# A change to a kernel

A Trainium2 kernel in raw Bass. Each change is traced through the code before it is run; then its result is given, and at the end why.

## The inputs

From the reference program:

~~~python
kernel_name = 'mk_gnn_resnorm_d1_gnn_r8_8d9e11'
_drawn_inputs = setup_inputs
def setup_inputs(seed: int=0):
    np.random.seed(seed)
    _w = jnp.asarray
    def _rec_inputs():
        import jax
        import jax.numpy as jnp
        _gk = jax.random.key(seed)
        x = -0.000202 + 1 * jax.random.normal(jax.random.fold_in(_gk, 1), (6250, 256), jnp.float32)
        src = jax.random.randint(jax.random.fold_in(_gk, 2), (200000,), 0, 6250, jnp.int32)
        dst = jax.random.randint(jax.random.fold_in(_gk, 3), (200000,), 0, 6250, jnp.int32)
        _o = jnp.argsort(dst, stable=True)
        src = src[_o]
        dst = dst[_o]
        return (x, src, dst)
    x, src, dst = _rec_inputs()
    def _L0_gnn_setup():
        import jax, jax.numpy as jnp
        import numpy as np
        N_NODES = 3125
        N_EDGES = 50000
        D = 256
        key = jax.random.key(seed)
        k1, k2, k3, k4, k5 = jax.random.split(key, 5)
        feat = jax.random.normal(k1, (N_NODES, D), dtype=jnp.float32)
        src = jax.random.randint(k2, (N_EDGES,), 0, N_NODES, dtype=jnp.int32)
        dst = jax.random.randint(k3, (N_EDGES,), 0, N_NODES, dtype=jnp.int32)
        a = float(np.sqrt(6.0 / (D + D)))
        W1 = jax.random.uniform(k4, (D, D), minval=-a, maxval=a, dtype=jnp.float32)
        W2 = jax.random.uniform(k5, (D, D), minval=-a, maxval=a, dtype=jnp.float32)
        b = jnp.zeros((D,), dtype=jnp.float32)
        return {'feat': feat, 'W1': W1, 'W2': W2, 'b': b, 'src': src, 'dst': dst}
    _L0_gnn_all = _L0_gnn_setup()
    _L0_gnn_in = {k: v for k, v in _L0_gnn_all.items() if k in ('W1', 'W2', 'b')}
    del _L0_gnn_all
    return {'x': x, 'src': src, 'dst': dst, 'L0_gnn_W1': _L0_gnn_in['W1'], 'L0_gnn_W2': _L0_gnn_in['W2'], 'L0_gnn_b': _L0_gnn_in['b']}
def setup_inputs(seed=0):
    import zlib
    import numpy as np
    out = dict(_drawn_inputs(seed))
    spreads = {'L0_gnn_b': (0.0, 0.8)}
    factors = {'L0_gnn_W2': 5.306}
    for name, (base, spread) in spreads.items():
        noise = np.random.default_rng([zlib.crc32(name.encode()), seed]).standard_normal(out[name].shape)
        drawn = base * np.exp(spread * noise) if base else spread * noise
        out[name] = jnp.asarray(drawn.astype(out[name].dtype))
    for name, factor in factors.items():
        out[name] = (out[name] * factor).astype(out[name].dtype)
    return out
~~~

## The kernel

This version passes the check below. Parts that the changes do not touch are left out, as marked.

~~~python
from contextlib import ExitStack
import concourse.bass as bass
from concourse import mybir
F32 = mybir.dt.float32
F32R = mybir.dt.float32r
BF16 = mybir.dt.bfloat16
I32 = mybir.dt.int32
F16 = mybir.dt.float16
ALU = mybir.AluOpType
ACT = mybir.ActivationFunctionType
AX_X = mybir.AxisListType.X
P = 128
TILES = 8
UNIT = 2
RING = 7
QUARTERS = 4
W = 48
NEAR = 3
LAG = 2
GATHER_BLOCKS = 16
# ... lines 21 to 27 left out
HALVES = 2
# ... lines 29 to 32 left out
HT = 16
# ... lines 34 to 41 left out
KEYS_AT = 22
TURN_STEP = 2
LAST_SOONER = 3
HOT_WINDOWS = 2
HOT_RING = 3
PAIR_RING = 4
# ... lines 48 to 54 stand in the diff
    BLOCKS = -(-N // P)
    BG = GATHER_BLOCKS
    BD = BLOCKS - BG
    ROWS_LAST = N - (BLOCKS - 1) * P
    HIST_GROUPS = -(-E // (P * HT))
    GROUPS = BG * QUARTERS + 1
    TT = HIST_GROUPS * HT
    GT = -(-(GROUPS + 1) // QUARTERS) * QUARTERS * TILES
    WN = LISTS_W * LIST_N
    WT = LISTS_W
    WB = P // WN
    HT2 = HOT_WINDOWS * WT
    BATCHES = BD * WB // HOT_WINDOWS
    LISTS_B = WB * WT
    SETS = -(-BLOCKS * LISTS_B // P)
    GSETS = BG * LISTS_B // P
    DSETS = SETS - GSETS
    ND0 = BG * P
# ... lines 73 to 75 left out
    assert BG * LISTS_B % P == 0 and TAB >= BD * LISTS_B and LKEYS % 2 == 0 and LKEYS <= P
    assert WB % HOT_WINDOWS == 0 and TILES % UNIT == 0
    ROW_CHUNKS = starts.shape[1]
# ... lines 79 to 81 left out
    assert SET_N & (SET_N - 1) == 0
    assert src_t.shape == (P, TT) and GT * P <= E
    y_dram = nc.dram_tensor("y_parts", [BLOCKS * P, PARTS * D], BF16, kind="Internal").ap()
    ctx = ExitStack()
    with ctx:
        def sb(name, shape, dt):
            return ctx.enter_context(nc.sbuf_tensor(name, shape, dt))
        def sem(name):
            return ctx.enter_context(nc.semaphore(name))
        ident = sb("ident", [P, P], F32)
# ... lines 92 to 98 left out
        w1_sb = sb("w1_sb", [P, H, D], F32)
        w2_sb = sb("w2_sb", [P, H, D], F32)
# ... lines 101 to 107 left out
        rs = sb("rs", [P, BLOCKS], F32)
# ... lines 109 to 130 left out
        def sbt(name, shape, dt):
            return tables.enter_context(nc.sbuf_tensor(name, shape, dt))
# ... lines 133 to 148 left out
        yp = sb("yp", [P, BLOCKS, HALVES * D], F32R)
# ... lines 150 to 158 left out
        STORED = [16 * sum(1 + (c >= CHUNKS - PARTED) for c in range(i, CHUNKS, STAGE)) for i in range(STAGE)]
        def pair_up(Q):
            nc.scalar.copy(pairs[:, Q % PAIR_RING, :, :, :],
                           tab[:, :, Q * HT2:(Q + 1) * HT2].unsqueeze(3).to_broadcast([P, 2, HT2, 2])
                           ).then_inc(s_pairs, 1)
        def place_hots(Q, k):
            cols, hots = ((LKEYS, key_hot), (P, lo_hot))[k]
            last = nc.vector.tensor_tensor(
                hots[:, Q % HOT_RING, :, :].rearrange("p t (c two) -> p t c two", two=2),
                iota_bps[:, 0:cols].rearrange("p (c two) -> p c two", two=2).unsqueeze(1)
                .to_broadcast([P, HT2, cols // 2, 2]),
                pairs[:, Q % PAIR_RING, k, :, :].unsqueeze(2).to_broadcast([P, HT2, cols // 2, 2]),
# ... lines 171 to 174 left out
        with ph1:
            def sb1(name, shape, dt):
# ... lines 177 to 229 left out
            with nc.Block() as block:
                @block.sync
                def _(sp):
                    sp.dma_start(starts_i[:, :], starts[:, :]).then_inc(s_starts, 16)
                    sp.dma_start(src_i[:, :], src_t[:, :]).then_inc(s_src, 16)
                    sp.dma_start(dst_f[:, :], dst_t[:, 0:GT]).then_inc(s_dst, 16)
                    sp.dma_start(xs[:, 0:BLOCKS - 1, :],
                                 x[0:(BLOCKS - 1) * P, :].rearrange("(c p) d -> p c d", p=P)).then_inc(s_x, 16)
                    sp.wait_ge(s_pad, 1)
                    sp.dma_start(xs[0:ROWS_LAST, BLOCKS - 1, :], x[(BLOCKS - 1) * P:N, :]).then_inc(s_x, 16)
                    sp.dma_start(w1_sb[:, :, :], w1.rearrange("(h p) d -> p h d", p=P)).then_inc(s_w, 16)
                    sp.dma_start(w2_sb[:, :, :], w2.rearrange("(h p) d -> p h d", p=P)).then_inc(s_w, 16)
# ... lines 242 to 247 left out
                    for c in range(CHUNKS - PARTED):
                        sp.wait_ge(s_p2, c + 1)
                        store(c, 0, PARTS * D)
                    for c in range(CHUNKS - PARTED, CHUNKS):
                        sp.wait_ge(s_p1, c + 1)
                        store(c, 0, 2 * D)
                    for c in range(CHUNKS - PARTED, CHUNKS):
                        sp.wait_ge(s_p2, c + 1)
                        store(c, 2 * D, PARTS * D)
                    sp.wait_ge(s_w, 48)
                @block.gpsimd
                def _(pool):
# ... lines 260 to 299 left out
                    for i, g in enumerate(pooled):
                        pool.wait_ge(s_pairs1, 2 * (sum(g * HT >= t1 for _, t1 in PAIR_PARTS) + 1))
# ... lines 302 to 310 left out
                def _(dve):
# ... lines 312 to 349 left out
                    def factor_hots(g):
                        part = sum(g * HT >= t1 for _, t1 in PAIR_PARTS)
                        dve.wait_ge(s_pairs1, 2 * (part + 1))
                        at = slice(g * HT, (g + 1) * HT)
# ... lines 354 to 385 left out
                    def list_keys():
# ... lines 387 to 392 left out
                        nc.vector.scalar_tensor_tensor(out=wkey[:, GSETS:, 1, :], in0=wkey[:, GSETS:, 1, :],
                                                       scalar=float(BLOCKS), in1=wbits[:, 1, :, :],
                                                       op0=ALU.mult, op1=ALU.add).then_inc(s_wkey, 1)
# ... lines 396 to 416 left out
                    nc.vector.tensor_tensor(rs[:, :], rs[:, :], rtmp[:, :], ALU.mult).then_inc(s_rs, 1)
# ... lines 418 to 452 left out
                def _(act):
# ... lines 454 to 463 left out
                    def steps(i):
# ... lines 465 to 470 left out
                        else:
# ... lines 472 to 474 left out
                            for t in range(HT):
                                last = nc.scalar.activation(hi_step[:, k % 2, t, :], iota_b[:, 0:HI_COLS], ACT.Sign,
                                                            bias=half_hi[:, g * HT + t:g * HT + t + 1])
                        last.then_inc(s_step, 1)
                    def list_table(b):
# ... lines 480 to 482 left out
                        nc.scalar.copy(into, wt_ps[:, b % 2, 0:m * P]).then_inc(s_wtc, 1)
                    def coverage():
                        act.wait_ge(s_tables, 1)
                        act.wait_ge(s_limits, 1)
                        nc.scalar.activation(minus_i[:, :], ident[:, :], ACT.Copy, scale=-1.0).then_inc(s_identr, 1)
                        nc.scalar.copy(ident_r[:, :], ident[:, :]).then_inc(s_identr, 1)
                        nc.scalar.activation(offset[:, :], rel[:, 0:GROUPS * TILES, 0], ACT.Square, bias=limits[:, 0:1]
                                             ).then_inc(s_square, 1)
                        nc.scalar.activation(side[:, :], dst_f[:, 0:GROUPS * TILES], ACT.Sign, scale=-1.0,
                                             bias=limits[:, 2:3], accum_out=met[:, 0:1]).then_inc(s_met, 1)
                        act.wait_ge(s_square, 1)
                        act.wait_ge(s_met, 1)
                        nc.scalar.activation(side[:, :], offset[:, :], ACT.Sign, scale=-1.0, bias=limits[:, 1:2],
                                             accum_out=met[:, 1:2]).then_inc(s_met, 1)
                    for i in range(len(stepped)):
                        if i == len(stepped) // 2:
                            coverage()
                        if i == kept_by[0] - 1:
                            act.wait_ge(s_lowbits, 1)
                            nc.scalar.copy(wkey[:, GSETS:, 0, :], wbits[:, 0, :, :]).then_inc(s_lowf, 1)
# ... lines 503 to 507 left out
                    nc.scalar.copy(step_sums[:, :], step_ps[0:LO_COLS, 0:2 * BLOCKS]).then_inc(s_stepsum, 1)
# ... lines 509 to 517 left out
                    def first_part(c):
# ... lines 519 to 522 left out
                        nc.scalar.copy(stage[:, c % STAGE, 0:b1 - b0, 0:D], yp[:, b0:b1, 0:D].bitcast(F32)
                                       ).then_inc(s_p0, 1)
                    def middle_part(c):
                        b0, b1 = X_CHUNKS[c]
                        act.wait_ge(s_r, c + 1)
                        nc.scalar.copy(stage[:, c % STAGE, 0:b1 - b0, D:2 * D], rest_ps[:, c % 2, 0:b1 - b0, :]
# ... lines 529 to 546 left out
                def _(pe):
                    pe.wait_ge(s_iota, 1)
                    for c in range(ROW_CHUNKS):
                        pe.wait_ge(s_below, sum(c >= c1 for _, c1 in BELOW_PARTS) + 1)
# ... lines 551 to 574 left out
                    def turn_lists(b):
# ... lines 576 to 582 left out
                        for i in range(m):
                            into = wt_ps[:, b % 2, i * P:(i + 1) * P]
                            if k == 1:
                                last = nc.tensor.transpose(into, wkey[:, s + i, 0, :], ident[:, :])
                            else:
                                nc.tensor.matmul(into, wkey[:, s + i, 1, :], ident[:, :] if s >= GSETS else ident_b[:, :],
                                                 start=True, stop=False)
                                last = nc.tensor.matmul(into, thr[:, s + i:s + i + 1].to_broadcast([P, P]), ident_b[:, :],
# ... lines 591 to 606 left out
                    def remainder(c):
                        b0, b1 = X_CHUNKS[c]
                        by_vector = sum(k <= c for k in FIRST_BY_VECTOR)
# ... lines 610 to 618 left out
                        for b in range(b0, b1, 2):
                            to = min(b + 2, b1)
                            into = rest_ps[:, c % 2, b - b0:to - b0, :]
                            for half in range(HALVES):
# ... lines 623 to 630 left out
        with ph2:
            def sb2(name, shape, dt):
                return ph2.enter_context(nc.sbuf_tensor(name, shape, dt))
            def ps2(name, shape, dt=F32):
                return ph2.enter_context(nc.psum_tensor(name, shape, dt))
            sb2("early_room", [P, PAIR_RING * 2 * HT2 * 2 + HOT_RING * HT2 * (P + LKEYS)], BF16)
            hot = sb2("hot", [P, 2, TILES, W], BF16)
# ... lines 638 to 650 stand in the diff
            stats = sb2("stats", [P, 2, 6], F32)
            mv = sb2("mv", [P, 2, 2], F32)
            veps = sb2("veps", [P, 2], F32)
            std = sb2("std", [P, 2], F32)
            rstd = sb2("rstd", [P, 2], F32)
            counts = sb2("counts", [P, 2, BLOCKS, P], F32R)
# ... lines 657 to 662 stand in the diff
            emb_ps = ps2("emb_ps", [P, 512])
            s_zero = sem("s_zero")
            s_rows = [sem(f"s_rows{q}") for q in range(RING)]
            s_hot = sem("s_hot")
            s_used = sem("s_used")
            s_acc = sem("s_acc")
# ... lines 669 to 685 stand in the diff
            DENSE = 1
            WINDOWS = BD * WB
            PRODUCTS = (BD + 1) * WB
            PIECES = 26
# ... lines 690 to 695 stand in the diff
                return slots[g]
            def last_group(j):
                return min(j * QUARTERS, GROUPS) - 1
# ... lines 699 to 714 stand in the diff
            acc_at = {group_slot(g) + ACC_AFTER: g for g in range(GROUPS)}
            ends = sorted([((d + 2) * WB, DENSE, d) for d in range(BD)] + [(gathered_from(b), 0, b) for b in range(BG)])
            assert all(b[0] - a[0] >= WB // 2 for a, b in zip(ends, ends[1:])) and ends[-1][0] + 16 < ALL
            ends[-1] = (ends[-1][0] - LAST_SOONER,) + ends[-1][1:]
            end_at = {at: n for n, (at, _, _) in enumerate(ends)}
            end_of = {(k, b): n for n, (_, k, b) in enumerate(ends)}
            def ends_due(u, after):
                return [end_at[u - after]] if u - after in end_at else []
            def node_block(n):
                _, k, b = ends[n]
                return b + BG if k == DENSE else b
            couples = sorted((end_of[k, b], k, tuple(range(b, min(b + 2, count))))
                             for k, count in ((0, BG), (DENSE, BD)) for b in range(0, count, 2))
            assert all(at >= i for i, (at, _, _) in enumerate(couples))
            TALLY = len(couples)
            FLAG = TALLY + 1
            def rows_in(n):
                return ROWS_LAST if node_block(n) == BLOCKS - 1 else P
            with nc.Block() as block:
                @block.sync
# ... lines 735 to 740 stand in the diff
                    for n in range(len(ends)):
                        at, m = node_block(n) * P, rows_in(n)
                        sp.wait_ge(s_o, n + 1)
                        sp.dma_start(out[at:at + m, :], emb[0:m, n % 2, :]).then_inc(s_out[n % 2], 16)
                        if n + 2 < len(ends):
                            load(n + 2)
                    for k in range(2):
                        sp.wait_ge(s_out[k], 16 * len(range(k, len(ends), 2)))
                @block.gpsimd
                def _(pool):
                    def gathers(k):
# ... lines 752 to 754 left out
                        for t in range(UNIT):
                            at = k * UNIT + t
                            nc.gpsimd.indirect_dma_start(
                                out=y_rows[:, k % RING, t, :], out_offset=None, in_=y_dram[:, :],
                                in_offset=bass.IndirectOffsetOnAxis(ap=idx_tab[:, at:at + 1], axis=0)
                            ).then_inc(s_rows[k % RING], 16)
                    nc.gpsimd.memset(gT[:, :, :], 0.0)
# ... lines 762 to 765 left out
                    for k in range(GROUPS * UNITS):
                        gathers(k)
                @block.scalar
                def _(act):
                    def keep_counts(u):
                        c, i = divmod(u, WB)
                        act.wait_ge(s_win, u + 1)
                        if i == 0 and c == 1:
                            for slot in range(STAGE):
                                act.wait_ge(s_ystore[slot], STORED[slot])
                        if i == 0 and c >= 2:
                            act.wait_ge(s_dense, c - 1)
# ... lines 778 to 809 stand in the diff
                        nc.scalar.activation(nrm[:, e:e + 1], ss[:, e:e + 1], ACT.Sqrt).then_inc(s_norm, 1)
                    def row_std(n):
                        e = n % 2
                        act.wait_ge(s_var, n + 1)
                        nc.scalar.activation(std[:, e:e + 1], veps[:, e:e + 1], ACT.Sqrt).then_inc(s_std, 1)
                    for u in range(ALL):
                        if u % HOT_WINDOWS == 0 and u < WINDOWS:
                            for w in range(u, u + HOT_WINDOWS):
                                keep_counts(w)
                            Q = u // HOT_WINDOWS + PAIR_RING
# ... lines 820 to 833 stand in the diff
                            row_std(n)
                @block.tensor
                def _(pe):
                    def group(g):
# ... lines 838 to 846 stand in the diff
                            for h in range(H):
                                for t in range(UNIT):
                                    for m in range(PARTS):
                                        of = m * D + h * P
                                        last = nc.tensor.matmul(grp_ps[:, h * W:(h + 1) * W],
                                                                y_rows[:, k % RING, t, of:of + P],
# ... lines 853 to 857 left out
                    def window(u):
                        i, Q = u % WB, u // HOT_WINDOWS
                        if u % HOT_WINDOWS == 0:
# ... lines 861 to 863 left out
                        for t in range(WT):
                            of = (u % HOT_WINDOWS) * WT + t
                            last = nc.tensor.matmul(win_ps[:, i % 2, t * LKEYS:(t + 1) * LKEYS],
                                                    lo_hot[:, Q % HOT_RING, of, :],
                                                    key_hot[:, Q % HOT_RING, of, :], start=True, stop=True)
                        last.then_inc(s_win, 1)
                    def product(u):
                        c, i = u // WB - 1, u % WB
# ... lines 872 to 899 stand in the diff
                        if n >= 1:
                            pe.wait_ge(s_emb, n)
                        if n < TALLY:
                            pe.wait_ge(s_mask, n + 1)
                            for j, _ in enumerate(couples[n][2]):
                                for i, sign in enumerate((ones_b, minus_b)):
# ... lines 906 to 911 left out
                        for i, w in enumerate((w1_sb, w2_sb)):
                            for h in range(H):
                                last = nc.tensor.matmul(emb_ps[:, 0:D], uvT[:, i * H + h, :], w[:, h, :],
                                                        start=(i == 0 and h == 0), stop=(i == 1 and h == H - 1))
                        last.then_inc(s_prod, 1)
                    for u in range(ALL):
                        if u in group_at:
                            group(group_at[u])
                        if u % HOT_WINDOWS == 0 and u < WINDOWS:
                            for w in range(u, u + HOT_WINDOWS):
# ... lines 922 to 933 stand in the diff
                    def one_hots(g):
                        if g >= 2:
                            dve.wait_ge(s_used, (g - 1) * UNITS)
                        nc.vector.tensor_tensor(
                            hot[:, g % 2, :, :].rearrange("p t (c two) -> p t c two", two=2),
                            iota_ps[:, 0:W].rearrange("p (c two) -> p c two", two=2).unsqueeze(1)
                            .to_broadcast([P, TILES, W // 2, 2]),
                            rel[:, g * TILES:(g + 1) * TILES, :].unsqueeze(2).to_broadcast([P, TILES, W // 2, 2]),
                            ALU.is_equal).then_inc(s_hot, 1)
                    def accumulate(g):
# ... lines 944 to 947 left out
                        dve.wait_ge(s_used, (g + 1) * UNITS)
                        if g >= 1:
                            dve.wait_ge(s_acc, g)
                        if j >= 1:
                            dve.wait_ge(s_near, j)
                        at = gT[:, (j % 2) * H:(j % 2) * H + H, bass.ds(base, W)]
# ... lines 954 to 961 stand in the diff
                        nc.vector.tensor_copy(gT[:, new, 0:keep], gT[:, old, P:P + keep])
                        nc.vector.memset(gT[:, new, keep:], 0.0).then_inc(s_near, 1)
                    links = [0]
                    def link(ins):
                        links[0] += 1
                        ins.then_inc(s_v, 1)
# ... lines 968 to 994 stand in the diff
                        _, k, blocks = couples[n]
                        keys = tab[:, 0, :] if k == DENSE else tab_g
                        for j, b in enumerate(blocks):
                            last = nc.vector.tensor_tensor(
                                masks[:, j, :, :, :],
                                keys[:, b * LISTS_B:(b + 1) * LISTS_B].unsqueeze(1).unsqueeze(3)
                                .to_broadcast([P, 2, LISTS_B, LIST_N]),
                                steps_at[:, :, :].unsqueeze(2).to_broadcast([P, 2, LISTS_B, LIST_N]), ALU.is_ge)
                        last.then_inc(s_mask, 1)
                    def in_degrees(n):
                        if n < TALLY:
                            _, k, blocks = couples[n]
                            at = slice(blocks[0] + BG, blocks[-1] + BG + 1) if k == DENSE else slice(blocks[0], blocks[-1] + 1)
                            nc.vector.tensor_copy(degrees[:, at], emb_ps[:, D:D + len(blocks)])
                            link(nc.vector.tensor_scalar(has[:, at], emb_ps[:, D:D + len(blocks)], 0.0, None, ALU.is_gt))
                        if n == TALLY:
                            nc.vector.reduce_sum(tally[:, 0:1], degrees[:, :], axis=AX_X)
                            nc.vector.reduce_sum(tally[:, 1:2], degrees[:, BG:], axis=AX_X)
                            link(nc.vector.tensor_tensor(tally[:, 2:3], met[:, 0:1], met[:, 1:2], ALU.add))
                            link(nc.vector.scalar_tensor_tensor(out=tally[:, 2:3], in0=tally[:, 2:3], scalar=0.5,
                                                                in1=tally[:, 0:1], op0=ALU.mult, op1=ALU.add))
                            nc.vector.tensor_tensor(edges[:, :], tally[:, 2:3], tally[:, 1:2], ALU.add).then_inc(s_tally, 1)
                        if n == FLAG:
                            nc.vector.tensor_scalar(general[0:1, :], emb_ps[0:1, D:D + 1], reached[0:1, 0:1],
                                                    float(2 * E + GROUPS), ALU.add, ALU.not_equal).then_inc(s_flag, 1)
                    def embed(n):
                        e, at = n % 2, node_block(n)
                        dve.wait_ge(s_prod, n + 1)
# ... lines 1023 to 1025 left out
                        link(nc.vector.scalar_tensor_tensor(out=emb[:, e, :], in0=emb_ps[:, 0:D], scalar=has[:, at:at + 1],
                                                            in1=bias_sb[:, :], op0=ALU.mult, op1=ALU.add))
                        nc.vector.scalar_tensor_tensor(out=emb[:, e, :], in0=emb[:, e, :], scalar=0.01,
                                                       in1=emb[:, e, :], op0=ALU.mult, op1=ALU.max).then_inc(s_emb, 1)
                    def residual(n):
# ... lines 1031 to 1034 left out
                        link(nc.vector.scalar_tensor_tensor(out=emb[:, e, :], in0=emb[:, e, :], scalar=inv[:, e:e + 1],
                                                            in1=xb[:, e, :], op0=ALU.mult, op1=ALU.add))
                        link(nc.vector.bn_stats(stats[:, e, :], emb[:, e, :]))
                        nc.vector.nop(nofuse=True)
                        link(nc.vector.bn_aggr(mv[:, e, :], stats[:, e, :]))
                        nc.vector.tensor_scalar(veps[:, e:e + 1], mv[:, e, 1:2], 1e-5, None, ALU.add).then_inc(s_var, 1)
                    def layer_norm(n):
# ... lines 1042 to 1044 left out
                        nc.vector.tensor_scalar(emb[:, e, :], emb[:, e, :], mv[:, e, 0:1], rstd[:, e:e + 1],
                                                ALU.subtract, ALU.mult).then_inc(s_o, 1)
                    for u in range(ALL):
                        if u < WINDOWS and u // HOT_WINDOWS + 2 < BATCHES:
                            Q, k = u // HOT_WINDOWS + 2, u % HOT_WINDOWS
                            if k == 0 and u >= HOT_WINDOWS:
                                dve.wait_ge(s_win, u)
                            dve.wait_ge(s_pairs, Q + 1)
                            place_hots(Q, k)
                        if u in hot_at:
                            one_hots(hot_at[u])
                        for n in ends_due(u, SUMS_AFTER):
# ... lines 1057 to 1062 stand in the diff
                            if g % QUARTERS == 0:
                                move_on(g // QUARTERS)
                            if g == GROUPS:
                                move_on(BG + 1)
                        for n in ends_due(u, 10):
                            embed(n)
                        for n in ends_due(u, 13):
                            residual(n)
                        for n in ends_due(u, 16):
# ... lines 1072 to 1074 left out
        with ph3:
            def sb3(name, shape, dt):
                return ph3.enter_context(nc.sbuf_tensor(name, shape, dt))
            def ps3(name, shape):
                return ph3.enter_context(nc.psum_tensor(name, shape, F32))
# ... lines 1080 to 1085 left out
            assert PASSES * SPAN == BLOCKS
# ... lines 1087 to 1098 left out
            p_uvT = sb3("p_uvT", [P, 2 * H, P], F32)
# ... lines 1100 to 1137 left out
            with nc.Block() as block:
                @block.sync
                def _(sp):
                    with when_general(nc.sync):
                        sp.wait_ge(q_pad, 1)
                        sp.dma_start(p_src[0:LISTS, :], src.rearrange("(q e) -> q e", e=EDGES)).then_inc(q_edges, 16)
                        sp.dma_start(p_dsti[0:LISTS, :], dst.rearrange("(q e) -> q e", e=EDGES)).then_inc(q_edges, 16)
                        sp.wait_ge(q_edges, 32)
                        def stores(p):
                            for i in range(SPAN):
                                at = p * (SPAN * P) + i * P
                                n = rows_of(p, i)
                                sp.dma_start(p_x[0:n, :], x[bass.ds(at, n), :]).then_inc(q_x, 16)
                                sp.wait_ge(q_out, p * SPAN + (i + 1))
                                sp.dma_start(out[bass.ds(at, n), :], p_out[0:n, :]).then_inc(q_done, 16)
                                sp.wait_ge(q_done, (p * SPAN + (i + 1)) * 16)
                                sp.sem_inc(q_stored, 1)
                        sp.sem_inc(q_stored, 1)
                        run_passes(nc.sync, stores)
                @block.gpsimd
                def _(pool):
                    with when_general(nc.gpsimd):
# ... lines 1160 to 1165 left out
                        def gathers(turn, n, slot, t):
# ... lines 1167 to 1170 left out
                            for k in range(BATCH):
                                nc.gpsimd.indirect_dma_start(
                                    out=p_rows[:, slot, k, :], out_offset=None, in_=y_dram[:, :],
                                    in_offset=bass.IndirectOffsetOnAxis(ap=p_rownum[:, slot, k:k + 1], axis=0)
                                ).then_inc(q_rows[slot], 16)
                        run_passes(nc.gpsimd, lambda p: run_batches(nc.gpsimd, p, gathers))
                @block.scalar
                def _(act):
                    with when_general(nc.scalar):
                        act.wait_ge(q_edges, 32)
                        def numbers(turn, n, slot, t):
                            act.wait_ge(q_batch, n + 1)
                            nc.scalar.copy(p_rownum[:, slot, :],
                                           p_src[:, bass.ds(t * (SLOTS * BATCH) + slot * BATCH, BATCH)]
                                           ).then_inc(q_num, 1)
                        def ends(p):
# ... lines 1187 to 1201 left out
                def _(pe):
                    with when_general(nc.tensor):
                        def batch(turn, n, slot, t):
                            pe.wait_ge(q_rows[slot], turn * (16 * BATCH) + 16 * BATCH)
                            pe.wait_ge(q_hot, n + 1)
                            for k in range(BATCH):
                                for i in range(SPAN):
                                    lhsT = p_hot[:, slot % 2, k, i * P:(i + 1) * P]
                                    for m in range(PARTS):
                                        nc.tensor.matmul(sum_ps[:, i, 0:D], lhsT, p_rows[:, slot, k, m * D:(m + 1) * D],
# ... lines 1212 to 1215 left out
                        def blocks(p):
# ... lines 1217 to 1225 left out
                            for i in range(SPAN):
                                n = p * SPAN + i
                                pe.wait_ge(q_uv, n + 1)
                                for a in range(2):
                                    for h in range(H):
                                        last = nc.tensor.transpose(turn_ps[:, (a * H + h) * P:(a * H + h + 1) * P],
                                                                   p_uv[:, a, h * P:(h + 1) * P], ident[:, :])
                                last.then_inc(q_turned, 1)
                                pe.wait_ge(q_uvT, n + 1)
                                for a, w in enumerate((w1_sb, w2_sb)):
                                    for h in range(H):
                                        last = nc.tensor.matmul(sum_ps[:, i, 0:D], p_uvT[:, a * H + h, :], w[:, h, :],
                                                                start=(a == 0 and h == 0), stop=(a == 1 and h == H - 1))
# ... lines 1239 to 1241 left out
                        run_passes(nc.tensor, blocks)
                @block.vector
                def _(dve):
                    with when_general(nc.vector):
                        def one_hots(turn, n, slot, t):
                            dve.wait_ge(q_batch, n + (SLOTS - 1))
                            for k in range(BATCH):
                                last = nc.vector.tensor_scalar(
                                    p_hot[:, slot % 2, k, :], p_iota[:, :],
                                    p_dst[:, bass.ds(t * (SLOTS * BATCH) + (slot * BATCH + k), 1)], None, ALU.is_equal)
                            last.then_inc(q_hot, 1)
                        def link(ins, n, at):
                            ins.then_inc(q_v, 1)
                            dve.wait_ge(q_v, n * LINKS3 + at)
                        def ends(p):
                            run_batches(nc.vector, p, one_hots)
                            dve.wait_ge(q_sums, p + 1)
                            for i in range(SPAN):
# ... lines 1260 to 1262 left out
                                for a, op in enumerate((ALU.add, ALU.mult)):
                                    last = nc.vector.scalar_tensor_tensor(
                                        out=p_uv[:, a, :], in0=sum_ps[:, i, 0:D], scalar=rs[:, bass.ds(n, 1)],
                                        in1=p_x[:, :], op0=ALU.mult, op1=op)
                                last.then_inc(q_uv, 1)
                                dve.wait_ge(q_prod, n + 1)
                                link(nc.vector.scalar_tensor_tensor(
                                    out=p_emb[:, :], in0=sum_ps[:, i, 0:D], scalar=p_has[:, :], in1=bias_sb[:, :],
                                    op0=ALU.mult, op1=ALU.add), n, 1)
                                nc.vector.scalar_tensor_tensor(
                                    out=p_emb[:, :], in0=p_emb[:, :], scalar=0.01, in1=p_emb[:, :],
                                    op0=ALU.mult, op1=ALU.max).then_inc(q_emb, 1)
# ... lines 1275 to 1277 left out
                                link(nc.vector.scalar_tensor_tensor(
                                    out=p_y[:, :], in0=p_emb[:, :], scalar=p_inv[:, :], in1=p_x[:, :],
                                    op0=ALU.mult, op1=ALU.add), n, 4)
# ... lines 1281 to 1283 left out
                                nc.vector.tensor_scalar(p_veps[:, :], p_mv[:, 1:2], 1e-5, None,
                                                        ALU.add).then_inc(q_var, 1)
# ... lines 1286 to 1288 left out
                                nc.vector.tensor_scalar(p_out[:, :], p_y[:, :], p_mv[:, 0:1], p_rstd[:, :],
                                                        ALU.subtract, ALU.mult).then_inc(q_out, 1)
# ... lines 1291 to 1301 left out
                        run_passes(nc.vector, ends)
_INS = ['x', 'src', 'dst', 'L0_gnn_W1', 'L0_gnn_W2', 'L0_gnn_b']
def kernel(**inputs):
    import numpy as _np
# ... lines 1306 to 1310 left out
    for name in _INS:
        a = _np.ascontiguousarray(inputs[name])
        arrays[f"in_{name}_dram"] = a
        args.append(nc.dram_tensor(f"in_{name}_dram", a.shape, _mybir.dt.from_np(a.dtype), kind="ExternalInput").ap())
    edges = {k: _np.asarray(inputs[k]) for k in ('src', 'dst')}
    E = edges['src'].shape[0]
    rows = -(-E // LIST_STEP)
    tiles = -(-E // (P * HT)) * HT
    padded = {k: _np.pad(v, (0, tiles * P - E), constant_values=PAD_ID) for k, v in edges.items()}
    cols = -(-rows // P)
    words = {'src': padded['src'], 'dst': padded['dst'].astype(_np.float32).view(_np.int32)}
# ... lines 1322 to 1330 stand in the diff
    shape = tuple(inputs['x'].shape)
    args.append(nc.dram_tensor("out_0_dram", shape, _mybir.dt.float32, kind="ExternalOutput").ap())
    build(nc, *args)
    r = _run(nc, [arrays], core_ids=[0])
    return r.results[0]["out_0_dram"]
~~~

## The check

Each version is built for the chip and then run in the instruction-level simulator with its race detector on. The run must end, and the outputs must be finite and agree with the reference within bounds. A version can fail by a data race, a semaphore race, a deadlock, NaN or inf, wrong values, a read of memory that it has not written, or a refusal by the build. The simulator fills memory that was never written with NaN and refuses most reads of bytes that still belong to an earlier tile.

## Change 1, to the kernel above

~~~diff
--- before.py
+++ after.py
@@ -48,7 +48,7 @@
 SPAN = 7
 BATCH = 4
 SLOTS = 8
-def build(nc, x, src, dst, w1, w2, bias, src_t, dst_t, starts, spans, out):
+def build(nc, x, src, dst, w1, w2, bias, src_t, dst_t, x_t, starts, spans, out):
     N, D = x.shape
     E = src.shape[0]
     H = D // P
@@ -638,13 +638,13 @@
             masks = sb2("masks", [P, 2, 2, LISTS_B, LIST_N], BF16)
             tally = sb2("tally", [P, 3], F32)
             edges = sb2("edges", [P, 1], F32)
-            gb = sb2("gb", [P, H, P], F32)
             xb = sb2("xb", [P, 2, D], F32)
+            xT = sb2("xT", [P, 2, H, P], F32)
             low_sum = sb2("low_sum", [P, D], F32)
-            uv = sb2("uv", [P, 2, D], F32)
+            total = sb2("total", [P, D], F32)
+            totalT = total[:, :].rearrange("p (h n) -> p h n", n=P)
             uvT = sb2("uvT", [P, 2 * H, P], F32)
             emb = sb2("emb", [P, 2, D], F32)
-            squares = gb[:, 0, :].bitcast(BF16)
             ss = sb2("ss", [P, 2], F32)
             nrm = sb2("nrm", [P, 2], F32)
             inv = sb2("inv", [P, 2], F32)
@@ -657,6 +657,7 @@
             y_rows = sb2("y_rows", [P, RING, UNIT, PARTS * D], BF16)
             gT = sb2("gT", [P, 2 * H, NEAR * P + W], F32)
             grp_ps = ps2("grp_ps", [P, 512])
+            squares = grp_ps[:, D:2 * D]
             win_ps = ps2("win_ps", [P, 2, 512])
             g_ps = ps2("g_ps", [P, 2, 512])
             uvT_ps = ps2("uvT_ps", [P, 512])
@@ -669,17 +670,14 @@
             s_win = sem("s_win")
             s_cnt = sem("s_cnt")
             s_dense = sem("s_dense")
-            s_lowsum = sem("s_lowsum"); s_whole = sem("s_whole")
-            s_gb = sem("s_gb")
+            s_lowsum = sem("s_lowsum")
             s_near = sem("s_near")
-            s_g0 = sem("s_g0")
-            s_uv = sem("s_uv"); s_uvT = sem("s_uvT"); s_uvc = sem("s_uvc"); s_prod = sem("s_prod")
+            s_total = sem("s_total"); s_uvT = sem("s_uvT"); s_uvc = sem("s_uvc"); s_prod = sem("s_prod")
             s_emb = sem("s_emb"); s_sq = sem("s_sq"); s_norm = sem("s_norm"); s_v = sem("s_v")
             s_var = sem("s_var"); s_std = sem("s_std"); s_o = sem("s_o")
             s_mask = sem("s_mask"); s_tally = sem("s_tally"); s_flag = sem("s_flag")
             s_xb = [sem("s_xb0"), sem("s_xb1")]
             s_out = [sem("s_out0"), sem("s_out1")]
-            GAT = 192
             CW = H * W
             UNITS = TILES // UNIT
             SPLIT = [BLOCKS * i // WB for i in range(WB + 1)]
@@ -690,6 +688,8 @@
             ALL = PRODUCTS + PIECES
             ACC_AFTER = 3
             SUMS_AFTER = 4
+            FACTORS_AFTER = 6
+            WEIGHTS_AFTER = 8
             slots = [FIRST_SLOT + g * SLOTS_A_GROUP[0] // SLOTS_A_GROUP[1] for g in range(GROUPS)]
             slots = [slot + slot % HOT_WINDOWS for slot in slots]
             def group_slot(g):
@@ -699,16 +699,7 @@
             def gathered_from(b):
                 at = group_slot(last_group(b + LAG)) + ACC_AFTER
                 return at + (WB // 2 - at) % WB
-            for b in range(BG):
-                at = gathered_from(b)
-                for g in range(GROUPS):
-                    if at <= slots[g] < at + SUMS_AFTER + 2:
-                        slots[g] = at + SUMS_AFTER + 2
-                    if g >= 1:
-                        slots[g] = max(slots[g], slots[g - 1] + 2 * HOT_WINDOWS)
             assert all(b > a for a, b in zip(slots, slots[1:]))
-            gathered_at = [gathered_from(b) for b in range(BG)]
-            assert not any(at <= slot < at + SUMS_AFTER + 2 for at in gathered_at for slot in slots)
             assert not any(slot % HOT_WINDOWS for slot in slots)
             group_at = {group_slot(g): g for g in range(GROUPS)}
             hot_at = {(group_slot(g - 1) + 1 if g else 0): g for g in range(GROUPS)}
@@ -735,6 +726,8 @@
                 def _(sp):
                     def load(n):
                         at, m = node_block(n) * P, rows_in(n)
+                        sp.dma_start(xT[:, n % 2, :, :], x_t[at:at + P, :].rearrange("p (h n) -> p h n", n=P)
+                                     ).then_inc(s_xb[n % 2], 16)
                         sp.dma_start(xb[0:m, n % 2, :], x[at:at + m, :]).then_inc(s_xb[n % 2], 16)
                     load(0)
                     load(1)
@@ -778,32 +771,17 @@
                         nc.scalar.copy(counts[:, c % 2, :, i * WN:(i + 1) * WN],
                                        win_ps[:, i % 2, 0:KEYS].rearrange("p (d s) -> p s d", s=BLOCKS)
                                        ).then_inc(s_cnt, 1)
-                    def block_sums(b):
-                        j = b + LAG
-                        act.wait_ge(s_near, j)
-                        if b >= 1:
-                            act.wait_ge(s_g0, b)
-                        nc.scalar.copy(gb[:, :, :], gT[:, (j % 2) * H:(j % 2) * H + H, 0:P]).then_inc(s_gb, 1)
                     def low_sums(n):
                         _, _, b = ends[n]
                         at = node_block(n)
                         act.wait_ge(s_dense, b + 1)
                         if b >= 1:
-                            act.wait_ge(s_whole, b)
+                            act.wait_ge(s_total, end_of[DENSE, b - 1] + 1)
                         nc.scalar.activation(low_sum[:, :], g_ps[:, b % 2, D:HALVES * D], ACT.Copy,
                                              scale=rs[:, at:at + 1]).then_inc(s_lowsum, 1)
-                    def copy_uvT(n):
-                        act.wait_ge(s_uvT, n + 1)
-                        if n >= 1:
-                            act.wait_ge(s_prod, n)
-                        nc.scalar.copy(uvT[:, :, :], uvT_ps[:, :].rearrange("p (h n) -> p h n", n=P)
-                                       ).then_inc(s_uvc, 1)
                     def row_norm(n):
                         e = n % 2
                         act.wait_ge(s_emb, n + 1)
-                        read = sum(ends[end_of[0, b]][0] <= ends[n][0] + 10 for b in range(BG))
-                        if read:
-                            act.wait_ge(s_g0, read)
                         nc.scalar.activation(squares, emb[:, e, :], ACT.Square, accum_out=ss[:, e:e + 1]
                                              ).then_inc(s_sq, 1)
                         act.wait_ge(s_sq, n + 1)
@@ -820,14 +798,9 @@
                             if Q < BATCHES:
                                 act.wait_ge(s_lo, Q - PAIR_RING + 1)
                                 pair_up(Q)
-                        for n in ends_due(u, 0):
-                            if ends[n][1] != DENSE:
-                                block_sums(ends[n][2])
                         for n in ends_due(u, 1):
                             if ends[n][1] == DENSE:
                                 low_sums(n)
-                        for n in ends_due(u, 6):
-                            copy_uvT(n)
                         for n in ends_due(u, 10):
                             row_norm(n)
                         for n in ends_due(u, 13):
@@ -838,9 +811,6 @@
                         pe.wait_ge(s_hot, g + 1)
                         if g >= 1:
                             pe.wait_ge(s_acc, g)
-                        read = [end_of[0, b] for b in range(BG) if gathered_at[b] < slots[g]]
-                        if read:
-                            pe.wait_ge(s_uv, read[-1] + 1)
                         for q in range(UNITS):
                             k = g * UNITS + q
                             pe.wait_ge(s_rows[k % RING], (k // RING + 1) * (16 * UNIT))
@@ -872,28 +842,25 @@
                         if i == 0:
                             pe.wait_ge(s_cnt, (c + 1) * WB)
                             if c >= 2:
-                                pe.wait_ge(s_uv, end_of[DENSE, c - 2] + 1)
+                                pe.wait_ge(s_total, end_of[DENSE, c - 2] + 1)
                         for s in range(SPLIT[i], SPLIT[i + 1]):
                             last = nc.tensor.matmul(g_ps[:, c % 2, :], counts[:, c % 2, s, :], yp[:, s, :],
                                                     start=(s == 0), stop=(s == BLOCKS - 1))
                         if i == WB - 1:
                             last.then_inc(s_dense, 1)
-                    def turn_sums(b):
-                        pe.wait_ge(s_gb, b + 1)
-                        if b >= 1:
-                            pe.wait_ge(s_uv, end_of[0, b - 1] + 1)
-                        pe.wait_ge(s_acc, sum(slot <= gathered_at[b] for slot in slots))
-                        for h in range(H):
-                            last = nc.tensor.transpose(grp_ps[:, GAT + h * P:GAT + (h + 1) * P], gb[:, h, :], ident[:, :])
-                        last.then_inc(s_g0, 1)
-                    def turn_uv(n):
-                        pe.wait_ge(s_uv, n + 1)
+                    def turn_total(n):
+                        _, k, _ = ends[n]
                         if n >= 1:
                             pe.wait_ge(s_uvc, n)
-                        for i in range(2):
+                        if k == DENSE:
+                            pe.wait_ge(s_total, n + 1)
                             for h in range(H):
-                                last = nc.tensor.transpose(uvT_ps[:, (i * H + h) * P:(i * H + h + 1) * P],
-                                                           uv[:, i, h * P:(h + 1) * P], ident[:, :])
+                                last = nc.tensor.transpose(uvT_ps[:, h * P:(h + 1) * P], total[:, h * P:(h + 1) * P],
+                                                           ident[:, :])
+                        else:
+                            at = node_block(n)
+                            last = nc.tensor.matmul(uvT_ps[:, D:D + P], rs[:, at:at + 1].to_broadcast([P, P]),
+                                                    ident[:, :], start=True, stop=True)
                         last.then_inc(s_uvT, 1)
                     def weights(n):
                         pe.wait_ge(s_uvc, n + 1)
@@ -922,12 +889,9 @@
                                 window(w)
                         if WB <= u < PRODUCTS:
                             product(u)
-                        for n in ends_due(u, 1):
-                            if ends[n][1] != DENSE:
-                                turn_sums(ends[n][2])
-                        for n in ends_due(u, 5):
-                            turn_uv(n)
-                        for n in ends_due(u, 7):
+                        for n in ends_due(u, SUMS_AFTER + 1):
+                            turn_total(n)
+                        for n in ends_due(u, WEIGHTS_AFTER):
                             weights(n)
                 @block.vector
                 def _(dve):
@@ -954,8 +918,6 @@
                         nc.vector.tensor_tensor(at, at, grp_ps[:, 0:CW].rearrange("p (h w) -> p h w", h=H),
                                                 ALU.add).then_inc(s_acc, 1)
                     def move_on(j):
-                        if j > LAG + 1:
-                            dve.wait_ge(s_gb, j - 1 - LAG)
                         dve.wait_ge(s_acc, last_group(j) + 1)
                         keep = (NEAR - 1) * P + W
                         new, old = slice((j % 2) * H, (j % 2) * H + H), slice(((j + 1) % 2) * H, ((j + 1) % 2) * H + H)
@@ -968,27 +930,31 @@
                         dve.wait_ge(s_v, links[0])
                     def sums(n):
                         _, k, b = ends[n]
-                        e, at = n % 2, node_block(n)
+                        at = node_block(n)
                         if k == DENSE:
                             dve.wait_ge(s_lowsum, b + 1)
+                            nc.vector.scalar_tensor_tensor(out=total[:, :], in0=g_ps[:, b % 2, 0:D],
+                                                           scalar=rs[:, at:at + 1], in1=low_sum[:, :],
+                                                           op0=ALU.mult, op1=ALU.add).then_inc(s_total, 1)
+                    def factors(n):
+                        _, k, b = ends[n]
+                        e = n % 2
+                        dve.wait_ge(s_uvT, n + 1)
+                        if k == DENSE:
+                            sumT = uvT_ps[:, 0:D].rearrange("p (h n) -> p h n", n=P)
                         else:
-                            dve.wait_ge(s_g0, b + 1)
-                        dve.wait_ge(s_xb[e], (n // 2 + 1) * 16)
+                            j = b + LAG
+                            dve.wait_ge(s_near, j)
+                            sumT = totalT
+                            nc.vector.tensor_tensor(sumT, gT[:, (j % 2) * H:(j % 2) * H + H, 0:P],
+                                                    uvT_ps[:, D:D + P].unsqueeze(1).to_broadcast([P, H, P]),
+                                                    ALU.mult).then_inc(s_total, 1)
+                            dve.wait_ge(s_total, n + 1)
+                        dve.wait_ge(s_xb[e], (n // 2 + 1) * 32)
                         if n >= 1:
-                            dve.wait_ge(s_uvT, n)
-                        if k == DENSE:
-                            nc.vector.scalar_tensor_tensor(out=uv[:, 1, :], in0=g_ps[:, b % 2, 0:D],
-                                                           scalar=rs[:, at:at + 1], in1=low_sum[:, :],
-                                                           op0=ALU.mult, op1=ALU.add).then_inc(s_whole, 1)
-                            dve.wait_ge(s_whole, b + 1)
-                            nc.vector.tensor_tensor(uv[:, 0, :], uv[:, 1, :], xb[:, e, :], ALU.add)
-                            nc.vector.tensor_tensor(uv[:, 1, :], uv[:, 1, :], xb[:, e, :], ALU.mult).then_inc(s_uv, 1)
-                        else:
-                            g_in = grp_ps[:, GAT:GAT + D]
-                            nc.vector.scalar_tensor_tensor(out=uv[:, 0, :], in0=g_in, scalar=rs[:, at:at + 1],
-                                                           in1=xb[:, e, :], op0=ALU.mult, op1=ALU.add)
-                            nc.vector.scalar_tensor_tensor(out=uv[:, 1, :], in0=g_in, scalar=rs[:, at:at + 1],
-                                                           in1=xb[:, e, :], op0=ALU.mult, op1=ALU.mult).then_inc(s_uv, 1)
+                            dve.wait_ge(s_prod, n)
+                        nc.vector.tensor_tensor(uvT[:, 0:H, :], sumT, xT[:, e, :, :], ALU.add)
+                        nc.vector.tensor_tensor(uvT[:, H:2 * H, :], sumT, xT[:, e, :, :], ALU.mult).then_inc(s_uvc, 1)
                     def list_masks(n):
                         if n >= 1:
                             dve.wait_ge(s_prod, n)
@@ -1057,6 +1023,8 @@
                             sums(n)
                             if n < TALLY:
                                 list_masks(n)
+                        for n in ends_due(u, FACTORS_AFTER):
+                            factors(n)
                         if u in acc_at:
                             accumulate(acc_at[u])
                             g = acc_at[u] + 1
@@ -1322,9 +1290,13 @@
     spans = _np.stack([_np.lib.stride_tricks.sliding_window_view(words[k], P)[:rows * LIST_STEP:LIST_STEP]
                        for k in ('src', 'dst')], axis=1).reshape(rows, 2 * P)
     starts = _np.pad(edges['dst'][::LIST_STEP], (0, cols * P - rows), constant_values=PAD_ID).reshape(P, cols)
+    x = _np.asarray(inputs['x'])
+    blocks = -(-x.shape[0] // P)
+    x_t = _np.pad(x, ((0, blocks * P - x.shape[0]), (0, 0))).reshape(blocks, P, -1, P).transpose(0, 3, 2, 1
+                                                                                     ).reshape(blocks * P, -1)
     for name, a in (('src_t', padded['src'].reshape(tiles, P).T),
                     ('dst_t', padded['dst'].reshape(tiles, P).T.astype(_np.float32)),
-                    ('starts', starts), ('spans', spans)):
+                    ('x_t', x_t), ('starts', starts), ('spans', spans)):
         a = _np.ascontiguousarray(a)
         arrays[f"in_{name}_dram"] = a
         args.append(nc.dram_tensor(f"in_{name}_dram", a.shape, _mybir.dt.from_np(a.dtype), kind="ExternalInput").ap())
~~~

### Trace

1. Hunks, in order.
- `build` takes `x_t`.
- SBUF: `gb`, `uv` go; `xT` [P,2,H,P] F32 and `total` [P,D] F32 (view `totalT`) come.
- `squares` moves from `gb` (SBUF, bf16) to `grp_ps[:, D:2 * D]` (PSUM, F32).
- Semaphores: `s_whole`, `s_gb`, `s_g0`, `s_uv` go; `s_total` comes; `GAT` goes.
- `FACTORS_AFTER` = 6, `WEIGHTS_AFTER` = 8. The loop and assert that kept group slots away from gathered ends go.
- `load` issues a second DMA on `s_xb`.
- Scalar: `block_sums`, `copy_uvT` and the `s_g0` wait of `row_norm` go; `low_sums` waits on `s_total`.
- Tensor: `group` loses its `s_uv` wait; `turn_sums` goes; `turn_uv` becomes `turn_total`.
- Vector: `move_on` loses `s_gb`; `sums` is reduced; `factors` is new.
- Host: `x_t` is built.

2. Shapes: N = 6250, D = 256, H = 2, BLOCKS = 49, BG = 16, BD = 33, GROUPS = 65. Space: `gb` 1024 + `uv` 2048 bytes leave; `xT` 2048 + `total` 1024 enter. The net is 0.

3. Host layout. x padded to 6272 rows becomes (49,128,2,128) and transposes to (block, column in half, half, row), then (6272, 256). `x_t[at:at + P, :].rearrange("p (h n) -> p h n", n=P)` gives feature h*128+p of row n. The padding supplies all 128 rows of the last block. Argument order `src_t, dst_t, x_t, starts, spans` matches the signature.

4. Does the shared `s_xb` count hold? Each load adds 32 and `(n // 2 + 1) * 32` waits for both DMAs. The next load of that half follows `sp.wait_ge(s_o, n + 1)`, and `s_o` comes from `layer_norm(n)`, behind `factors(n)` and `residual(n)` on Vector. No later increment can fill in for an earlier one.

5. `turn_total`, dense: two transposes of `total` fill `uvT_ps[:, 0:256]`. Gathered: the stationary operand is `rs[:, at:at + 1].to_broadcast([P, P])`, the moving one `ident`, so out[m,n] = rs[n], at columns 256:384. Both are F32, like the other transposes. Then `totalT` = gT × rs[n], which is the right row scale with features on partitions. Each Vector instruction of `factors` has at most one PSUM tensor input, so the second-PSUM-input problem does not arise.

6. Counts of `s_total`: dense n increments in `sums` at end+4, gathered n in `factors` at end+6. With ends at least WB//2 apart, n increments before n+1 if WB//2 exceeds 2. WB rests on LISTS_W and LIST_N, whose lines are left out. The last end is 3 sooner, so its gap may shrink. If the last were dense, right after a gathered one and at most 2 behind it, `sums` would write `total` ahead of that earlier `factors`. Slots depend on FIRST_SLOT and SLOTS_A_GROUP, also left out, so this stays undecided and carries no verdict.

7. Buffer reuse. `total` is rewritten by `sums(n)` after `factors(n-1)` waited for `s_uvT >= n`, so TensorE had finished reading. `uvT` is rewritten after `dve.wait_ge(s_prod, n)`. `uvT_ps` is rewritten after `pe.wait_ge(s_uvc, n)`. For n = 0 nothing precedes. `g_ps` bank c%2 is rewritten after `s_total >= end_of[DENSE, c - 2] + 1`, and that increment sits on the instruction reading the bank; `low_sums` read it before via `s_lowsum`.

8. `gT` is now read by Vector itself at end+6, after `s_near >= j`. `move_on(j+1)` writes the other parity and `move_on(j+2)` comes eight groups later, behind its own wait on `s_acc` for an accumulate that Vector issues after this read, so losing `s_gb` removes protection only for a ScalarE reader that no longer exists.

9. Cycle check for a middle dense n: Scalar `low_sums` end+1, Vector `sums` end+4, Tensor `turn_total` end+5, Vector `factors` end+6, Tensor `weights` end+8, Vector `embed` end+10. Each wait looks back. With a last gap of 1, `factors(last)` at e+7 needs `weights(last-1)` at e+8, which needs `s_uvc` from e+6 and `s_emb` from `embed(last-2)`, at e+6 or earlier for a preceding gap of 4. No cycle appears.

10. `squares`. ScalarE runs `activation(squares, emb[:, e, :], ACT.Square, ...)` into columns 256:512 of `grp_ps`. That tensor is [P, 512] F32, exactly one 2 KiB bank. `group(g)` has TensorE write `grp_ps[:, h * W:(h + 1) * W]`, columns 0:96 of the same bank on the same partitions, and `accumulate` has Vector read 0:96. The bytes are disjoint, but the Trainium skill's PSUM page says two engines in one bank and quadrant at once collide even at disjoint columns, and that the guard must be by bank.

11. Does a wait keep them apart? `row_norm(n)` waits only `s_emb >= n + 1`, then its own `s_sq`. `group(g)` waits `s_hot`, `s_acc >= g` and the row arrivals; no wait on `s_sq` or `s_norm` is printed. The neighbouring `weights(n)` waits `s_emb`, which precedes `row_norm`'s write rather than following it. TensorE reaches `s_norm` only indirectly through much later work (residual to `s_o` feeds stores, then `s_xb`).

12. Do the two meet? There are 65 groups; about 34·WB + 26 units hold them. With WB = 8, for instance, that is one group per 4 to 5 units. Each of 49 blocks runs `row_norm` at end+10. A group whose slot lies at end+12 is issued by TensorE after `weights(n)` with no edge to that activation. Its matmuls may run while ScalarE writes 256 elements per partition. Groups with accumulate placed before `embed(n)` on Vector are ordered, the others are not.

13. The reverse side: `accumulate` on Vector at end+11 or +12 reads the bank, with no wait on `s_sq` until `residual` at end+13 (whose waits are partly left out). Vector against ScalarE is thus a second unordered pair. The old code ordered GAT reads against groups on other columns (`pe.wait_ge(s_uv, read[-1] + 1)`), which shows bank-level care; that wait and the slot spacing are deleted, and neither covered `row_norm`, whose `squares` were then in SBUF.

14. Could `squares` harm values without a collision? ScalarE writes leave the written-bits alone, the dtype is 4 bytes, and nobody reads `squares`. The data path stays correct, so the fault is a bank conflict only.

15. Weighing: layout, counts and waits of the new transposed path close on the printed lines, apart from the unseen gap constants. The unguarded ScalarE write in the `grp_ps` bank is open against some nearby groups and accumulates. The forecast is a race report on that bank; the remaining doubt is whether the detector judges by bank or by bytes.

Verdict before the run: it fails with a data race (chance of passing: 30 in 100).

### Result

The version failed with a data race.

~~~text
PsumBankConflict: PSUM bank conflict (core 0): DVE READ(grp_ps) and the earlier Activation WRITE(grp_ps) both use PSUM bank 1, partitions 0-31, and nothing orders them: the earlier instruction is Activation instruction #382 and engine DVE is only synchronized with Activation instructions through #378.
Prior Instruction I-5743 : ACT Activation wait:S[s_emb]>=1 out=[dt.float32@grp_ps_set+256:[[512, 128], [1, 256]], dt.float32@ss_set:[[2, 128], [1, 1]]] in=[dt.float32@emb_set:[[512, 128], [1, 256]], 0, 1, 0] func=ActivationFunctionType.Square  update:S[s_sq]++1
Current Instruction I-16461 : DVE TensorTensor out=[dt.float32@gT_set:R[DVE_tmp_16464][[1728, 128], [432, 2], [1, 48]]] in=[dt.float32@gT_set:R[DVE_tmp_16464][[1728, 128], [432, 2], [1, 48]], dt.float32@grp_ps_set:[[512, 128], [1, 96]]] op=AluOpType.add  update:S[s_acc]++1
~~~

## Trying a fix

Steps 10 to 13 found it. Activation instruction #382, I-5743, is the `squares` write of `row_norm(0)` in columns 256:512; I-16461 is step 13's `accumulate` read of 96 columns; DVE is synchronized only through #378. `squares` needs room outside PSUM: the spent `xT` half.

~~~diff
--- before.py
+++ after.py
@@ -640,5 +640,5 @@
             edges = sb2("edges", [P, 1], F32)
             xb = sb2("xb", [P, 2, D], F32)
-            xT = sb2("xT", [P, 2, H, P], F32)
+            xT = sb2("xT", [P, 2, D], F32)
             low_sum = sb2("low_sum", [P, D], F32)
             total = sb2("total", [P, D], F32)
@@ -658,5 +658,4 @@
             gT = sb2("gT", [P, 2 * H, NEAR * P + W], F32)
             grp_ps = ps2("grp_ps", [P, 512])
-            squares = grp_ps[:, D:2 * D]
             win_ps = ps2("win_ps", [P, 2, 512])
             g_ps = ps2("g_ps", [P, 2, 512])
@@ -727,6 +726,5 @@
                     def load(n):
                         at, m = node_block(n) * P, rows_in(n)
-                        sp.dma_start(xT[:, n % 2, :, :], x_t[at:at + P, :].rearrange("p (h n) -> p h n", n=P)
-                                     ).then_inc(s_xb[n % 2], 16)
+                        sp.dma_start(xT[:, n % 2, :], x_t[at:at + P, :]).then_inc(s_xb[n % 2], 16)
                         sp.dma_start(xb[0:m, n % 2, :], x[at:at + m, :]).then_inc(s_xb[n % 2], 16)
                     load(0)
@@ -783,5 +781,5 @@
                         e = n % 2
                         act.wait_ge(s_emb, n + 1)
-                        nc.scalar.activation(squares, emb[:, e, :], ACT.Square, accum_out=ss[:, e:e + 1]
+                        nc.scalar.activation(xT[:, e, :], emb[:, e, :], ACT.Square, accum_out=ss[:, e:e + 1]
                                              ).then_inc(s_sq, 1)
                         act.wait_ge(s_sq, n + 1)
@@ -954,6 +952,7 @@
                         if n >= 1:
                             dve.wait_ge(s_prod, n)
-                        nc.vector.tensor_tensor(uvT[:, 0:H, :], sumT, xT[:, e, :, :], ALU.add)
-                        nc.vector.tensor_tensor(uvT[:, H:2 * H, :], sumT, xT[:, e, :, :], ALU.mult).then_inc(s_uvc, 1)
+                        xT_n = xT[:, e, :].rearrange("p (h n) -> p h n", n=P)
+                        nc.vector.tensor_tensor(uvT[:, 0:H, :], sumT, xT_n, ALU.add)
+                        nc.vector.tensor_tensor(uvT[:, H:2 * H, :], sumT, xT_n, ALU.mult).then_inc(s_uvc, 1)
                     def list_masks(n):
                         if n >= 1:
~~~

ScalarE leaves the `grp_ps` bank. `s_uvc`, `s_prod` and `s_emb` order both `xT` reads of `factors(n)` before the square; the way through `s_sq`, `s_std` and `s_o`, whose waits in `layer_norm` are likely, orders it before `load(n + 2)`. Space and counts stay the same. The remaining risk is a second fault that the first one hid, such as the order of `s_total` increments at the last ends. Chance of passing: 80 in 100.

The patched version passed the check.

The pass confirms that, with `squares` out of `grp_ps`, the reported pair is gone. It cures the fault: in the printed lines of this phase ScalarE no longer touches that bank, and the transposed path stays. The forecast's "`squares` needs room outside PSUM" says too much: ordering waits would also have met the rule. No wait was added; the square now occupies an `xT` half that `load(n + 2)` refills only after `s_o`. The forecast's reliance on `layer_norm` rests on left-out lines. The patched version was not run on a chip.

## Why change 1 failed

The rule is per PSUM bank and 32-partition quadrant, reads and writes alike, as the Trainium skill's PSUM page states: two engines there need an ordering wait even where their bytes are disjoint. Before the change `squares` was `gb[:, 0, :].bitcast(BF16)` in SBUF, with a wait on `s_g0` to guard its reuse, so the row norm shared no bank with the groups.

On a chip, overlap of the two would raise PSUM_COLLISION; colliding reads mostly return wrong data, which here would be added into `gT` (not run).

The trace in hindsight. The verdict before the run was right. Steps 10 and 11 decided it, and step 13 named the reported pair, Vector against ScalarE; step 12's TensorE pair is likely but not in the message. Step 13 is true but incomplete in "`accumulate` on Vector at end+11 or +12": the loop calls `accumulate` before `residual` at the same u, so end+13 is exposed too.

Step 11 is false in "TensorE reaches `s_norm` only indirectly through much later work" by way of the stores and `s_xb`: `product` waits for `s_cnt`, which ScalarE raises in `keep_counts` calls that follow `row_norm` in its queue, and `group` waits for `s_hot` and `s_acc`, which Vector raises again after `residual`, whose wait for the row norm stands in left-out lines. These edges do not cover a group or an accumulate that comes before them, so the verdict stands.

Step 12 is false in "the others are not": a group at end+8 has its accumulate after `embed(n)`, yet TensorE issues it before `weights(n)`, so `s_prod` and `s_emb` order its matmuls before the square, and groups far enough behind are ordered by the edges above. Step 8 is false for j = 15 in "comes eight groups later": `move_on(17)` follows the accumulate of group 64, five groups after `move_on(15)`. Neither error touches the cause.

The doubt in step 15 is settled: the detector judges by bank. Step 6 rested on left-out lines for WB and the slots; the pass of the patched version showed no fault in the order of `s_total`.

To carry over. When an output is put into unused columns of a PSUM tensor, list every engine that touches that bank in the same 32-partition quadrants, and find an ordering, direct or through other waits, for each pair of accesses by different engines. Disjoint columns do not separate them.
